# A change to a kernel

A Trainium2 kernel in raw Bass. Each change is traced through the code before it is run; then its result is given, and at the end why.

## The inputs

From the reference program:

~~~python
kernel_name = 'mk_xattn_ffn_d4_seqx_r8_4d8c52'
~~~

The reference program's inputs, by name, type and shape:

~~~text
x: float32 [2, 256, 128]
ctx_1024: float32 [2, 512, 128]
fside_BxS2_0: float32 [2, 512]
L0_xattn_w_out: float32 [128, 128]
L0_xattn_b_out: float32 [128]
L0_ffn_Wg: float32 [128, 8]
L0_ffn_alpha: float32 [8]
L0_ffn_ln_w: float32 [8, 128]
L0_ffn_ln_b: float32 [8, 128]
L0_ffn_fc1_w: float32 [8, 128, 512]
L0_ffn_fc1_b: float32 [8, 512]
L0_ffn_fc2_w: float32 [8, 512, 128]
L0_ffn_fc2_b: float32 [8, 128]
L1_xattn_Wq: float32 [128, 128]
L1_xattn_bq: float32 [128]
L1_xattn_Wk: float32 [128, 128]
L1_xattn_bk: float32 [128]
L1_xattn_Wv: float32 [128, 128]
L1_xattn_bv: float32 [128]
L1_xattn_Wo: float32 [128, 128]
L1_xattn_bo: float32 [128]
L1_ffn_index_b: int32 [256]
L1_ffn_index_t: int32 [256]
L1_ffn_sw1: float32 [64, 128]
L1_ffn_sb1: float32 [64]
L1_ffn_sw2: float32 [64, 128]
L1_ffn_sb2: float32 [64]
L1_ffn_sw3: float32 [128, 64]
L1_ffn_sb3: float32 [128]
L1_ffn_s_ln_g: float32 [64]
L1_ffn_s_ln_b: float32 [64]
L1_ffn_sg_w: float32 [1, 128]
L1_ffn_sg_b: float32 [1]
L1_ffn_eg_w: float32 [8, 128]
L1_ffn_eg_b: float32 [8]
L1_ffn_exp_bias: float32 [8]
L1_ffn_ew1: float32 [8, 64, 128]
L1_ffn_eb1: float32 [8, 64]
L1_ffn_ew2: float32 [8, 64, 128]
L1_ffn_eb2: float32 [8, 64]
L1_ffn_ew3: float32 [8, 128, 64]
L1_ffn_eb3: float32 [8, 128]
L1_ffn_sel_ln_g: float32 [64]
L1_ffn_sel_ln_b: float32 [64]
L2_xattn_Wq: float32 [128, 128]
L2_xattn_Wk: float32 [128, 128]
L2_xattn_Wv: float32 [128, 128]
L2_ffn_clip_x: float32 [1]
L2_ffn_clip_down: float32 [1]
L2_ffn_w_gate: float32 [352, 128]
L2_ffn_w_up: float32 [352, 128]
L2_ffn_w_down: float32 [128, 352]
L3_xattn_Wq: float32 [128, 16, 64]
L3_xattn_bq: float32 [16, 64]
L3_xattn_Wk: float32 [128, 16, 64]
L3_xattn_bk: float32 [16, 64]
L3_xattn_Wv: float32 [128, 16, 64]
L3_xattn_bv: float32 [16, 64]
L3_xattn_Wo: float32 [16, 64, 128]
L3_xattn_bo: float32 [128]
L3_ffn_ln1_w: float32 [128]
L3_ffn_ln2_w: float32 [128]
L3_ffn_wqkv: float32 [192, 128]
L3_ffn_wo: float32 [128, 128]
L3_ffn_gate_w: float32 [8, 128]
L3_ffn_w13: float32 [8, 512, 128]
L3_ffn_w2: float32 [8, 128, 256]
~~~

## The kernel

This version passes the check below. Parts that the changes do not touch are left out, as marked.

~~~python
from contextlib import ExitStack
import numpy as np
import concourse.bass as bass
from concourse import mybir
F32 = mybir.dt.float32
BF16 = mybir.dt.bfloat16
I32 = mybir.dt.int32
U32 = mybir.dt.uint32
ALU = mybir.AluOpType
ACT = mybir.ActivationFunctionType
AX_X = mybir.AxisListType.X
ABSMAX = bass.bass_isa.ReduceOp.absmax
P = 128
NT = 4
T = NT * P
B = 2
SQ = T // B
SK = 512
NK = B * SK
KT = NK // P
H = 16
HD = 8
NPART = 3
PAD = 96
MROW = PAD + 4 * NPART
VW = 32
G = 8
# ... lines 28 to 33 left out
DH3 = 64
# ... lines 35 to 56 left out
def mega_kernel(nc, d, out_dram, stop=99):
    ctx = ExitStack()
    with ctx:
        def sb(name, shape, dt=F32):
            return ctx.enter_context(nc.sbuf_tensor(name, shape, dt))
# ... lines 62 to 75 left out
        REP = sb("REP", [P, 4 * H * PAD], BF16)
        REPv = REP[:, :].rearrange("p (t h r) -> p t h r", t=4, h=H)
        VX = sb("VX", [P, 8192])
# ... lines 79 to 82 left out
        K3 = VX[:, :].rearrange("p (r k) -> p r k", r=8)
        V3 = Kst[:, :, :].rearrange("p h k -> p (h k)").bitcast(F32).rearrange("p (k n) -> p k n", k=KT)
        FC = sb("FC", [P, 8192])
        fc1 = FC[:, 0:4096].rearrange("p (e f) -> p e f", e=E)
        fc2 = FC[:, 4096:8192].rearrange("p (e c n) -> p e c n", e=E, c=4)
        Q3 = FC[:, :].rearrange("p (h t) -> p h t", h=H)
        w13 = FC[:, 0:4096].rearrange("p (e f) -> p e f", e=E)
        w2e = FC[:, 4096:6144].rearrange("p (e c n) -> p e c n", e=E, c=2)
        W3 = REP[:, :].bitcast(F32).rearrange("p (m n) -> p m n", m=3)
        OT3 = REP[:, 0:4096].bitcast(F32).rearrange("p (r q) -> p r q", r=8)
        PR = sb("PR", [P, 8192])
# ... lines 94 to 115 left out
        V4 = FC[:, 7168:7680].rearrange("p (t h w) -> p t h w", t=NT, h=KV3)
# ... lines 117 to 131 left out
        OT3b = [OT3, scr[:, :].rearrange("p (r q) -> p r q", r=8)]
        parts = sb("parts", [P, NPART, SK + SQ], BF16)
        rest = sb("rest", [P, T])
        ctxT = sb("ctxT", [P, NK])
# ... lines 136 to 143 left out
        rstd = sb("rstd", [P, 64])
        mxs = sb("mxs", [P, 2, 2, 4])
# ... lines 146 to 156 stand in the diff
        i8 = sb("i8", [P, NT, E], U32)
        i8f = sb("i8f", [P, NT, E])
# ... lines 159 to 166 left out
        def bank(b, n=1):
            return ps[:, b:b + n, :].rearrange("p b n -> p (b n)")
        def bankb(b):
            return ps[:, b, :].bitcast(BF16)
        names = """ld_const ld_x ld_ctxT ld_ctx ld_cols ld_rows ld_sel ld_wa ld_wb ld_fc1 ld_fc2
            ld_w12 ld_w3s ld_b12 ld_w2 ld_wd ld_w3 ld_idx ld_w13 ld_w2e
            dve_done pool_done act_done setup_dve setup_pool
# ... lines 174 to 182 left out
            wscale_ready wq_ready wq_turned wq_read ax_ready ax_all scales_ready clip_ready clip_exp xq_ready xq_turned
            xqT_ready g2_ready sg_ready h2_ready hq_ready y2_ready y2_read y2_turned
            k3_ready k3_act v3_ready v3_act v3_biased q3_ready q3_dve q3_act q3_zero bq3_ready
            s3_ready nm3_ready p3_ready t3_ready pt3_ready pv3_ready sums3_read wide3_ready wide3_used o3_ready
            rope_turned rope_read qkv_ready v4_ready
            stored""".split()
        S = {n: sem(n) for n in names}
# ... lines 190 to 199 left out
        for n, (_, _, heads) in enumerate(tiles):
# ... lines 201 to 215 left out
        def stack_copy(eng, n, tl, h0, nh):
# ... lines 217 to 219 left out
            to = dst[0:PAD, h0:h0 + nh, t * P:(t + 1) * P]
            return eng.tensor_copy(to, src) if eng is nc.vector else eng.copy(to, src)
        def spread(eng, n):
            kind, t, heads = tiles[n]
            j, done = {nc.gpsimd: (0, s.rep_pool), nc.scalar: (1, s.rep_act), nc.vector: (2, s.rep_dve)}[eng]
            at = {"k": P * (t % 4), "q": SK + P * (t % 2), "4": 160 * t + P, "r": 160 * t}[kind]
            eng.wait_ge(s.parts_ready, NPART * PARTS_TILL[n] + j + 1)
            if n >= 4:
                eng.wait_ge(s.rep_turned, lots_till[n - 4])
            v = REPv[:, n % 4, 0:heads, 0:72].rearrange("p h (i j c) -> p h i j c", i=3, j=3)
            to = v[:, :, j, :, :] if kind in "qr" else v[:, :, :, j, :]
            src = parts[:, j, at:at + heads * HD].rearrange("p (h o c) -> p h o c", h=heads, o=1)\
                .to_broadcast([P, heads, 3, HD])
            i = eng.copy(to, src) if eng is nc.scalar else eng.tensor_copy(to, src)
            i.then_inc(done, 1)
        def spread_and_stack(eng, to_spread, to_stack):
# ... lines 236 to 242 left out
            for n in to_spread:
                spread(eng, n)
# ... lines 245 to 249 left out
        N3 = 2 * H * B
# ... lines 251 to 256 stand in the diff
            return g, u // 2, u % 2, h0 + u // 2, b
# ... lines 258 to 269 left out
        def _(sp):
# ... lines 271 to 278 left out
            sp.dma_start(ctxT[:, :], d["ctxT"]).then_inc(s.ld_ctxT, 16)
# ... lines 280 to 290 left out
            if stop > 2:
                sp.wait_ge(s.rep_turned, lots_till[PHASE_TILES[1][-1]])
                sp.dma_start(W3, d["w3"]).then_inc(s.ld_w3, 16)
            if stop > 7:
                sp.wait_ge(s.pv3_ready, G)
# ... lines 296 to 304 left out
        def _(pool):
            chain = [0]
            def link(ins):
                chain[0] += 1
                ins.then_inc(s.pool_done, 1)
                pool.wait_ge(s.pool_done, chain[0])
            pool.memset(nhalf[:, :], -0.5).then_inc(s.setup_pool, 1)
            pool.memset(VX[:, 0:4096], 0.0).then_inc(s.setup_pool, 1)
            pool.wait_ge(s.setup_pool, 2)
            pool.memset(Vaug[:, :, :, HD:HD + 1], 1.0).then_inc(s.setup_pool, 1)
# ... lines 315 to 321 left out
            spread(pool, 0)
            spread(pool, 1)
# ... lines 324 to 334 stand in the diff
                spread(pool, n)
# ... lines 336 to 346 left out
            def quantise(dst, src, inv, tmp):
# ... lines 348 to 353 stand in the diff
                rstd_of(5)
            if stop >= 6:
# ... lines 356 to 362 left out
                for i in range(2):
# ... lines 364 to 377 stand in the diff
            if stop >= 8:
                pool.wait_ge(s.proj_ready, 3)
                pool.memset(REP[:, :].bitcast(F32), 0.0).then_inc(s.setup_pool, 1)
                rstd_of(8)
                rstd_of(9)
                for n in PHASE_TILES[2]:
                    spread(pool, n)
                rstd_of(10)
        @block.scalar
        def _(act):
# ... lines 388 to 395 left out
            def attention(a):
                scale = SCALES[a]
                for step in range(G + 5):
                    g = step - 2
                    n_units = (UNIT[a + 1] - UNIT[a]) // G
                    for part in range(2):
                        if 0 <= g < G:
                            for u in range(part * n_units // 2, (part + 1) * n_units // 2):
# ... lines 404 to 408 left out
                                act.activation(PRg[:, g % 2, u * 1024:u * 1024 + width],
                                               bank(3 + 2 * (n % 2), 2)[:, 0:width], ACT.Exp,
                                               scale=scale).then_inc(s.p_ready, 1)
                        if part == 0 and 0 <= step - 1 < G:
# ... lines 413 to 416 left out
                            act.copy(Qst[PAD:MROW, h0:h0 + 4, b * SQ:(b + 1) * SQ],
                                     bankb(2)[0:12, 0:SQ].unsqueeze(1).to_broadcast([12, 4, SQ]))\
                               .then_inc(s.mrow_ready, 1)
                    if 0 <= step - 3 < G:
                        m = groups(a, step - 3)
                        act.wait_ge(s.pv_ready, m + 1)
                        if groups(a, step - 3) >= 2:
# ... lines 424 to 429 stand in the diff
                        act.wait_ge(s.nm3_ready, i + 1)
                        if i >= 8:
                            act.wait_ge(s.t3_ready, i - 7)
                        act.activation(P3[:, i % 8, :], bank(S_BANKS[i % 3]), ACT.Exp,
# ... lines 434 to 436 left out
                    if j >= 0:
                        g, c, qt, _, _ = unit3(j)
# ... lines 439 to 441 left out
                        to = PRg[:, g % 2, c * 1024:(c + 1) * 1024].rearrange("p (k q) -> p k q", k=4)
                        act.copy(to[:, :, qt * P:(qt + 1) * P],
# ... lines 444 to 446 left out
                act.copy(OT[:, :], bank(0)).then_inc(s.onatT_ready, 1)
# ... lines 448 to 453 stand in the diff
                act.wait_ge(s.ld_cols, 16)
                ln_out(1)
                act.wait_ge(s.gate_diff, 1)
                act.activation(gt[:, :, 1], gt[:, :, 0], ACT.Exp).then_inc(s.gate_exp, 1)
# ... lines 458 to 466 left out
            if stop >= 3:
# ... lines 468 to 473 stand in the diff
                ln_out(4)
                act.wait_ge(s.logit_ready, 2)
                act.wait_ge(s.gate_diff, 2)
                act.activation(comb[:, :, :], lg[:, :, :], ACT.Exp, scale=-1.0).then_inc(s.gate_exp, 1)
                act.wait_ge(s.gate_diff, 3)
                act.activation(gt[:, :, 1], gt[:, :, 0], ACT.Exp).then_inc(s.gate_exp, 1)
                for t in range(NT):
                    act.wait_ge(s.hh_ready, t + 1)
                    act.activation(SL[:, t, :, :], HH[:, t, :, 0:H1], ACT.Silu).then_inc(s.silu_ready, 1)
                def values3(n0, n1):
                    for n in range(n0, n1):
                        k, half = n // 2, n % 2
                        act.wait_ge(s.v3_ready, n + 1)
                        act.copy(V3[:, k, half * 512:(half + 1) * 512], bank(n % 3)).then_inc(s.v3_act, 1)
# ... lines 488 to 494 left out
                        .then_inc(s.zT_act, 1)
# ... lines 496 to 502 stand in the diff
                ln_out(5)
                act.wait_ge(s.ld_rows, 16)
                act.activation(qs[:, 8:10], RB["clip"], ACT.Exp, scale=-1.0).then_inc(s.clip_exp, 1)
                for t in range(NT):
                    if t == 2:
                        keys3(2, 4)
                    act.wait_ge(s.nm2_ready, t + 1)
                    act.activation(P2[:, t, :], bank(t), ACT.Exp, bias=qs[:, 16 + t:17 + t],
                                   accum_out=qs[:, 20 + t:21 + t]).then_inc(s.p2_ready, 1)
                    act.wait_ge(s.p2_turned, t + 1)
# ... lines 513 to 519 stand in the diff
                        i = act.copy(wgT[:, n, :, :].rearrange("p c n -> p (c n)"), bankb(1 + n)[:, 0:3 * P])
                    else:
# ... lines 522 to 527 stand in the diff
                for c in range(3):
                    n = P if c < 2 else I2R
# ... lines 530 to 535 stand in the diff
                for r in range(8):
                    act.wait_ge(s.q3_ready, r + 1)
                    act.activation(Q3[DH3:P, 2 * r + 1, :], bank(4 + r % 2)[DH3:P, :], ACT.Identity,
                                   bias=bq3s[DH3:P, r:r + 1], scale=float(DH3) ** -0.5).then_inc(s.q3_act, 1)
                attention3()
            if stop >= 8:
                ln_out(9)
                act.wait_ge(s.setup_pool, 5)
# ... lines 544 to 548 left out
                act.activation(lg[:, :, 0:E], lg[:, :, 0:E], ACT.Exp).then_inc(s.gate_exp, 1)
                for e in range(E):
                    for c in range(2):
# ... lines 552 to 554 left out
                        act.activation(SG[:, c, :], bank(c), ACT.Silu).then_inc(s.act_ready, 1)
        @block.vector
        def _(dve):
            chain = [0]
            def link(ins):
                chain[0] += 1
                ins.then_inc(s.dve_done, 1)
                dve.wait_ge(s.dve_done, chain[0])
            told = {}
            def signal(ins, name):
                told[name] = told.get(name, 0) + 1
                ins.then_inc(S[name], 1)
                dve.wait_ge(S[name], told[name])
# ... lines 568 to 620 left out
            def attention(a):
                for step in range(G + 4):
# ... lines 623 to 625 left out
                    if 0 <= step - 4 < G:
# ... lines 627 to 629 left out
                        link(dve.reciprocal(rden[:, :, :].unsqueeze(3), o[:, :, :, HD:HD + 1]))
                        b, h0 = group_heads(a, g)
                        to = Onat[:, 2 * b:2 * b + 2, HD * h0:HD * h0 + 4 * HD].rearrange(
                            "p t (c w) -> p t c w", c=4)
                        dve.tensor_tensor(to, o[:, :, :, 0:HD],
                                          rden[:, :, :].unsqueeze(3).to_broadcast([P, 2, 4, HD]), ALU.mult)\
                            .then_inc(s.o_ready, 1)
                    if step < G:
# ... lines 638 to 641 left out
                        to = mp[:, step % 2, :, :, :]
# ... lines 643 to 645 left out
                        link(dve.tensor_scalar(to[:, :, 0, :], m, -1.0, None, ALU.mult))
                        link(dve.scalar_tensor_tensor(out=r, in0=m, scalar=-1.0, in1=to[:, :, 0, :],
                                                      op0=ALU.mult, op1=ALU.subtract))
                        link(dve.tensor_copy(to[:, :, 1, :], r))
                        dve.tensor_tensor(to[:, :, 2, :], r, to[:, :, 1, :], ALU.subtract)\
                            .then_inc(s.m_ready, 1)
            def attention3():
                for i in range(PV3 + 8 * G + 3):
# ... lines 654 to 656 left out
                                          negate=True).then_inc(s.nm3_ready, 1)
# ... lines 658 to 684 stand in the diff
                                      bank(1).rearrange("p (t n) -> p t n", t=NT), ALU.add)
                signal(i, 'x_ready') if last else link(i)
            def add_row(row):
                link(dve.tensor_tensor(x[:, :, :], x[:, :, :],
                                       RB[row].unsqueeze(1).to_broadcast([P, NT, P]), ALU.add))
            def one_hots(n_hot):
                link(dve.tensor_copy(i8f[:, :, :], i8[:, :, :]))
                for j in range(n_hot):
                    i = dve.tensor_tensor(oh[:, j, :, :], C["eidx"].unsqueeze(1).to_broadcast([P, NT, E]),
                                          i8f[:, :, j:j + 1].to_broadcast([P, NT, E]), ALU.is_equal)
# ... lines 695 to 702 left out
            def mix(j0, j1):
                for j, w in ((0, j0), (1, j1)):
                    i = dve.tensor_tensor(oh[:, j, :, :], oh[:, j, :, :],
# ... lines 706 to 711 stand in the diff
            dve.tensor_copy(identb[:, :], C["ident"]).then_inc(s.setup_dve, 1)
            dve.tensor_copy(maskb[:, 0, :], C["mask_n"]).then_inc(s.setup_dve, 1)
            dve.tensor_copy(maskb[:, 1, :], C["mask_t"]).then_inc(s.setup_dve, 1)
            xn_f = xn[:, :, :].rearrange("p t n -> p (t n)")
            for b in range(B):
# ... lines 717 to 724 left out
                split(xn_f[:, b * SQ:(b + 1) * SQ], SK, SQ)
# ... lines 726 to 730 left out
            if stop >= 2:
# ... lines 732 to 738 left out
                signal(dve.tensor_tensor(gt[:, :, 0], v8[:, :, 1], v8[:, :, 0], ALU.subtract), 'gate_diff')
# ... lines 740 to 876 left out
            if stop >= 5:
# ... lines 878 to 886 left out
                dve.tensor_copy(rest[:, :], bank(1)).then_inc(s.q2_read, 1)
# ... lines 888 to 903 left out
            if stop >= 6:
# ... lines 905 to 912 left out
                dve.wait_ge(s.ax_all, 1)
# ... lines 914 to 931 left out
                dve.wait_ge(s.ax_all, 2)
# ... lines 933 to 938 left out
                dve.tensor_scalar(rest[:, :], bank(6), qs[:, 10:11], None, ALU.mult).then_inc(s.y2_read, 1)
                dve.wait_ge(s.y2_turned, 1)
                signal(dve.tensor_tensor(x[:, :, :], x[:, :, :], bank(7).rearrange("p (t n) -> p t n", t=NT),
                                       ALU.add), 'x_ready')
            if stop >= 7:
                signal(dve.tensor_scalar(bq3s[:, :], CB["bq3"], float(DH3) ** -0.5, None, ALU.mult), 'bq3_ready')
                normalise(7)
                for r in range(8):
                    dve.wait_ge(s.q3_ready, r + 1)
                    dve.tensor_scalar(Q3[0:DH3, 2 * r, :], bank(4 + r % 2)[0:DH3, :], float(DH3) ** -0.5,
                                      bq3s[0:DH3, r:r + 1], ALU.mult, ALU.add).then_inc(s.q3_dve, 1)
# ... lines 950 to 952 left out
                signal(dve.tensor_tensor(x[:, :, :], x[:, :, :], bank(1).rearrange("p (t n) -> p t n", t=NT),
                                       ALU.add), 'x_ready')
            if stop >= 8:
                x_f = x[:, :, :].rearrange("p t n -> p (t n)")
                dve.tensor_copy(zT, x_f)
# ... lines 958 to 965 stand in the diff
                for pair in range(2):
                    dve.wait_ge(s.qkv_ready, pair + 1)
                    src = bank(1 + pair)[:, 0:384].rearrange("p (t n) -> p t n", t=2)
                    for j in range(2):
# ... lines 970 to 973 left out
                        cb = cos4[:, t, :].unsqueeze(1).to_broadcast([P, 20, HD])
                        sb_ = sin4[:, t, :].unsqueeze(1).to_broadcast([P, 20, HD])
# ... lines 976 to 978 left out
                        i = dve.tensor_copy(V4[:, t, :, 0:HD],
                                            src[:, j, 160:192].rearrange("p (h c) -> p h c", c=HD))
                signal(i, 'v4_ready')
# ... lines 982 to 984 left out
                dve.wait_ge(s.setup_pool, 5)
# ... lines 986 to 994 left out
                signal(dve.tensor_tensor(lg[:, :, 0:E], lg[:, :, 0:E], gt[:, :, 0:1].to_broadcast([P, NT, E]),
# ... lines 996 to 1020 left out
        def _(pe):
# ... lines 1022 to 1064 left out
            def scores_exp(a, g, part):
# ... lines 1066 to 1068 left out
                for u in range(part * n_units // 4, (part + 1) * n_units // 4):
# ... lines 1070 to 1080 left out
                    elif u == 0:
                        for c in range(0, 4, 2):
                            ok = o[:, c * SQ:(c + 2) * SQ].rearrange("p (c q) -> p c q", c=2)
                            pe.matmul(ok, K4[0:PAD, h0 // 4, b * SQ:b * SQ + P],
                                      Qst[0:PAD, h0 + c:h0 + c + 2, b * SQ:(b + 1) * SQ], start=True, stop=False)
                            for j in range(2):
                                pe.matmul(ok[:, j, :], onesel[0:MROW, c + j, :],
                                          Qst[0:MROW, h0 + c + j, b * SQ:(b + 1) * SQ], start=False, stop=False)
                            i = pe.matmul(ok[:, :, 0:P], identb[:, :],
                                          maskb[:, 1, :].unsqueeze(1).to_broadcast([P, 2, P]),
                                          start=False, stop=True)
                    else:
                        ok = o[:, 0:512].rearrange("p (c q) -> p c q", c=4)
                        pe.matmul(ok, K4[0:PAD, h0 // 4, b * SQ + P:(b + 1) * SQ],
                                  Qst[0:PAD, h0:h0 + 4, b * SQ + P:(b + 1) * SQ], start=True, stop=False)
                        for j in range(4):
                            pe.matmul(ok[:, j, :], onesel[0:MROW, j, :],
                                      Qst[0:MROW, h0 + j, b * SQ + P:(b + 1) * SQ], start=False, stop=False)
                        i = pe.matmul(ok, identb[:, :], maskb[:, 1, :].unsqueeze(1).to_broadcast([P, 4, P]),
                                      start=False, stop=True)
                    i.then_inc(s.st_ready, 1)
            def turn_max(a, g):
# ... lines 1103 to 1107 left out
                if n and (back >= 0 or g == 0):
                    pe.wait_ge(s.o_ready, a * G + back + 1 if g else a * G)
# ... lines 1110 to 1112 left out
                i.then_inc(s.m_turned, 1)
            def probs_values(a, g, chunks):
# ... lines 1115 to 1120 stand in the diff
                o = bank(7)[:, (n % 2) * SQ:(n % 2 + 1) * SQ]
                if a == 2:
                    for c in range(4 if chunks[0] == 0 else 0):
                        pe.matmul(o[32 * c:32 * c + VW, :], V4[:, 2 * b, h0 // 4, :], pr[:, c * SQ:(c + 1) * SQ],
                                  start=True, stop=False)
                    for c in range(4 if chunks[-1] == 3 else 0):
                        i = pe.matmul(o[32 * c:32 * c + VW, P:SQ], V4[:, 2 * b + 1, h0 // 4, :],
                                      pr[:, 1024 + c * P:1024 + (c + 1) * P], start=False, stop=True)
                else:
                    for k in chunks:
                        for c in range(4):
                            i = pe.matmul(o[32 * c:32 * c + VW, :], Vaug[:, 4 * b + k, h0 + c, :],
                                          pr[:, c * 1024 + k * SQ:c * 1024 + (k + 1) * SQ],
# ... lines 1134 to 1136 left out
            def turn_out(a, g):
                n = groups(a, g)
                pe.wait_ge(s.ot_ready, n + 1)
                pe.wait_ge(s.mrow_ready, min(groups(a, g) + 3, (a + 1) * G))
# ... lines 1141 to 1143 left out
                for t in range(2):
                    i = pe.transpose(bank(2)[:, 256 + t * P:256 + (t + 1) * P],
                                     OT[:, m * SQ + t * P:m * SQ + (t + 1) * P], ident)
                i.then_inc(s.ot_turned, 1)
            def attention(a):
                for step in range(G + 4):
                    for part in range(4):
# ... lines 1151 to 1160 left out
            def attention3():
                for i in range(PV3 + 8 * G):
                    if i < N3:
                        _, _, qt, h, b = unit3(i)
# ... lines 1165 to 1167 left out
                        pe.matmul(bank(S_BANKS[i % 3]), Q3[:, h, q0:q0 + P], K3[:, h // 2, b * SK:(b + 1) * SK],
                                  start=True, stop=True).then_inc(s.s3_ready, 1)
                    j = i - LAG
                    if 0 <= j < N3:
# ... lines 1172 to 1174 left out
                        for k in range(4):
                            ins = pe.transpose(bank(T_BANKS[j % 2])[:, k * P:(k + 1) * P],
                                               P3[:, j % 8, k * P:(k + 1) * P], ident)
                        ins.then_inc(s.t3_ready, 1)
                    g, q = divmod(i - PV3, 8)
                    if not 0 <= g < G:
                        continue
                    b, h0 = group_heads(2, g)
                    if q == 0:
                        pe.wait_ge(s.pt3_ready, 8 * (g + 1))
                        pe.wait_ge(s.v3_biased, 4 * (b + 1))
                        if g >= 2:
                            pe.wait_ge(s.o3_ready, g - 1)
                    pr = PRg[:, g % 2, :]
                    r, k = q // 4, q % 4
                    for c in range(2):
                        pv = pe.matmul(bank(O_BANKS[g % 2])[DH3 * c:DH3 * (c + 1), r * SQ:(r + 1) * SQ],
                                       V3[:, 4 * b + k, DH3 * (h0 + 2 * r + c):DH3 * (h0 + 2 * r + c + 1)],
                                       pr[:, (2 * r + c) * 1024 + k * SQ:(2 * r + c) * 1024 + (k + 1) * SQ],
                                       start=(k == 0), stop=(k == 3))
                    if q == 2:
                        pe.wait_ge(s.wide3_ready, g + 1)
                        if g:
# ... lines 1198 to 1204 stand in the diff
                        pv.then_inc(s.pv3_ready, 1)
            def project(n, a, w):
                pe.wait_ge(s.o_ready, (a + 1) * G)
# ... lines 1208 to 1210 left out
                pe.wait_ge(s.onatT_ready, min(n, 2) + 1)
                for t in range(NT):
# ... lines 1213 to 1220 stand in the diff
                                      WD["wo3"][:, r * P:(r + 1) * P], start=(r == 0), stop=(r == 7))
                i.then_inc(s.proj_ready, 1)
            pe.wait_ge(s.setup_dve, 4)
# ... lines 1224 to 1230 stand in the diff
            if stop >= 2:
# ... lines 1232 to 1296 left out
            if stop >= 4:
# ... lines 1298 to 1324 left out
                for n in range(2 * KT):
                    if n >= 3:
                        pe.wait_ge(s.v3_act, n - 2)
                    pe.matmul(bank(n % 3), ctxT[:, (n // 2) * P:(n // 2 + 1) * P],
                              W3[:, 2, (n % 2) * 512:(n % 2 + 1) * 512], start=True, stop=True)\
# ... lines 1330 to 1346 left out
                    i = pe.matmul(o, combT[:, t * P:(t + 1) * P], b9s[:, :], start=False, stop=True)
                i.then_inc(s.y_ready, 1)
# ... lines 1349 to 1357 stand in the diff
                for n in range(2):
                    pe.matmul(bank(6 + n), WD["wk2"], ctxT[:, n * 512:(n + 1) * 512], start=True, stop=True)\
                        .then_inc(s.kv2_ready, 1)
                for n in range(2):
                    pe.wait_ge(s.kv2_read, n + 1)
                    for k in range(4):
                        i = pe.matmul(bank(6 + n)[:, k * P:(k + 1) * P], ctxT[:, (4 * n + k) * P:(4 * n + k + 1) * P],
# ... lines 1365 to 1367 left out
                keys3(0, 2)
# ... lines 1369 to 1373 left out
                for t in range(NT):
                    pe.matmul(bank(t), rest[:, t * P:(t + 1) * P], KT2[:, (t // 2) * SK:(t // 2 + 1) * SK],
                              start=True, stop=True).then_inc(s.s2_ready, 1)
                keys3(2, 4)
                for t in range(NT):
                    pe.wait_ge(s.k3_act, t + 1)
# ... lines 1380 to 1383 left out
                for t in range(NT):
                    pe.wait_ge(s.pt2_ready, t + 1)
                    for k in range(4):
                        i = pe.matmul(bank(0)[:, t * P:(t + 1) * P], PT2[:, t, k, :], V2[:, 4 * (t // 2) + k, :],
# ... lines 1388 to 1394 stand in the diff
                        i = pe.transpose(bankb(1 + m)[:, c * P:(c + 1) * P], wq2i[:, m, c, :], identb[:, :])
                    i.then_inc(s.wq_turned, 1)
                for c in range(3):
# ... lines 1398 to 1415 stand in the diff
                    i = pe.matmul(bank(6), wdT[0:n, c, :], hqT[0:n, c, :], start=(c == 0), stop=(c == 2))
                i.then_inc(s.y2_ready, 1)
                pe.wait_ge(s.y2_read, 1)
                for t in range(NT):
                    i = pe.transpose(bank(7)[:, t * P:(t + 1) * P], rest[:, t * P:(t + 1) * P], ident)
                i.then_inc(s.y2_turned, 1)
            if stop >= 7:
                turn_xn(7)
                pe.wait_ge(s.lnT_ready, 6)
                for r in range(8):
# ... lines 1426 to 1428 left out
                    pe.matmul(bank(4 + r % 2), W3[:, 0, r * P:(r + 1) * P], lnT[:, :], start=True, stop=True)\
# ... lines 1430 to 1432 left out
                pe.wait_ge(s.q3_zero, H)
# ... lines 1434 to 1565 left out
~~~

## The check

Each version is built for the chip and then run in the instruction-level simulator with its race detector on. The run must end, and the outputs must be finite and agree with the reference within bounds. A version can fail by a data race, a semaphore race, a deadlock, NaN or inf, wrong values, a read of memory that it has not written, or a refusal by the build. The simulator fills memory that was never written with NaN and refuses most reads of bytes that still belong to an earlier tile.

## Change 1, to the kernel above

~~~diff
--- before.py
+++ after.py
@@ -146,11 +146,11 @@
         mr = sb("mr", [P, 8])
         mp = sb("mp", [P, 2, 2, NPART, 4], BF16)
         rden = sb("rden", [P, 2, 4])
-        rden3 = sb("rden3", [P, SQ])
+        warmth = sb("warmth", [P, 2])
         nm3 = sb("nm3", [P, 8])
         sum3 = sb("sum3", [P, 16])
         rsum3 = sb("rsum3", [P, 8])
-        rwide3 = sb("rwide3", [P, 8, 32])
+        rwide3 = sb("rwide3", [P, 8, DH3])
         bq3s = sb("bq3s", [P, 8])
         lg = sb("lg", [P, NT, NU])
         v8 = sb("v8", [P, NT, E])
@@ -251,6 +251,8 @@
         S_BANKS, T_BANKS, O_BANKS = (0, 1, 3), (4, 5), (6, 7)
         LAG = 4
         PV3 = 8 + LAG
+        def k3_bank(n):
+            return 4 + n % 4 if n < 12 else 6 + n % 2
         def unit3(n):
             g, u = n // 8, n % 8
             b, h0 = group_heads(2, g)
@@ -324,11 +326,11 @@
             rstd_of(0)
             for n in range(2, 6):
                 spread(pool, n)
+            for n in range(6, 12):
+                spread(pool, n)
             pool.wait_ge(s.ld_ctx, 16)
             pool.tensor_copy(Vaug[:, :, :, 0:HD], CTXN.rearrange("p k (h c) -> p k h c", h=H))\
                 .then_inc(s.setup_pool, 1)
-            for n in range(6, 12):
-                spread(pool, n)
             for k in range(1, 4):
                 rstd_of(k)
             for n in PHASE_TILES[1]:
@@ -348,6 +350,11 @@
                 link(pool.tensor_scalar(tmp, src, inv, ROUND, ALU.mult, ALU.add))
                 link(pool.tensor_scalar(tmp, tmp, -ROUND, QMAX, ALU.add, ALU.min))
                 return pool.tensor_scalar(dst, tmp, -QMAX - 1.0, None, ALU.max)
+            def clear_q3(heads):
+                for h in heads:
+                    p0 = DH3 * ((h + 1) % 2)
+                    pool.memset(Q3[p0:p0 + DH3, h, :], 0.0).then_inc(s.q3_zero, 1)
+                    pool.wait_ge(s.q3_zero, (h - 6) % H + 1)
             if stop >= 5:
                 bias_values(0)
                 bias_values(1)
@@ -364,14 +371,13 @@
                     pool.wait_ge(s.ax_ready, i + 1)
                     pool.partition_all_reduce(qs[:, 1 + 2 * i:2 + 2 * i], qs[:, 2 * i:2 * i + 1], P, ABSMAX)\
                         .then_inc(s.ax_all, 1)
+                    pool.wait_ge(s.ax_all, i + 1)
                     if i == 0:
+                        clear_q3(range(6, H))
                         bias_values(2)
             if stop >= 7:
                 pool.wait_ge(s.y2_ready, 1)
-                for h in range(H):
-                    p0 = DH3 * ((h + 1) % 2)
-                    pool.memset(Q3[p0:p0 + DH3, h, :], 0.0).then_inc(s.q3_zero, 1)
-                    pool.wait_ge(s.q3_zero, h + 1)
+                clear_q3(range(0, 6))
                 rstd_of(7)
                 for k in range(3, KT):
                     bias_values(k)
@@ -424,6 +430,8 @@
                             act.wait_ge(s.ot_turned, groups(a, step - 3) - 1)
                         act.copy(OT[:, (m % 2) * SQ:(m % 2 + 1) * SQ], bank(7)[:, (m % 2) * SQ:(m % 2 + 1) * SQ])\
                             .then_inc(s.ot_ready, 1)
+            def warm(func):
+                act.activation(warmth[:, 1:2], warmth[:, 0:1], func)
             def attention3():
                 for i in range(N3 + LAG):
                     if i < N3:
@@ -448,6 +456,8 @@
             act.wait_ge(s.setup_dve, 1)
             for b in range(B):
                 spread_and_stack(act, range(6 * b, 6 * b + 6), range(6 * b, 6 * b + 6))
+            warm(ACT.Exp)
+            act.wait_ge(s.setup_pool, 4)
             attention(0)
             onat_out(0)
             if stop >= 2:
@@ -468,6 +478,7 @@
                 ln_out(3)
                 for b in range(B):
                     spread_and_stack(act, range(12 + 6 * b, 18 + 6 * b), range(12 + 6 * b, 18 + 6 * b))
+                warm(ACT.Exp)
                 attention(1)
                 onat_out(1)
             if stop >= 4:
@@ -496,7 +507,7 @@
             def keys3(n0, n1):
                 for n in range(n0, n1):
                     act.wait_ge(s.k3_ready, n + 1)
-                    act.activation(K3[:, n // 2, (n % 2) * 512:(n % 2 + 1) * 512], bank(4 + n % 4),
+                    act.activation(K3[:, n // 2, (n % 2) * 512:(n % 2 + 1) * 512], bank(k3_bank(n)),
                                    ACT.Identity, bias=CB["bk3"][:, n // 2:n // 2 + 1]).then_inc(s.k3_act, 1)
             if stop >= 5:
                 keys3(0, 2)
@@ -513,7 +524,8 @@
                     act.copy(PT2[:, t, :, :].rearrange("p k q -> p (k q)"), bank(4 + t))\
                         .then_inc(s.pt2_ready, 1)
             if stop >= 6:
-                keys3(4, 16)
+                keys3(4, 8)
+                warm(ACT.Silu)
                 for n in range(3):
                     act.wait_ge(s.wq_turned, n + 1)
                     if n < 2:
@@ -522,6 +534,7 @@
                         act.copy(wdT[:, 0:2, :].rearrange("p c n -> p (c n)"), bankb(3)[:, 0:2 * P])
                         i = act.copy(wdT[0:I2R, 2, :], bankb(3)[0:I2R, 2 * P:3 * P])
                     i.then_inc(s.wq_read, 1)
+                keys3(8, 12)
                 act.wait_ge(s.xq_turned, 1)
                 act.copy(xqT[:, :], bankb(0)[:, 0:T]).then_inc(s.xqT_ready, 1)
                 act.wait_ge(s.scales_ready, 1)
@@ -530,6 +543,7 @@
                     act.wait_ge(s.g2_ready, 2 * c + 1)
                     act.activation(SG[0:n, c, :], bank(c)[0:n, :], ACT.Silu, scale=qs[0:n, 28 + c:29 + c])\
                         .then_inc(s.sg_ready, 1)
+                keys3(12, 16)
             if stop >= 7:
                 ln_out(7)
                 act.wait_ge(s.bq3_ready, 1)
@@ -658,27 +672,26 @@
                     g, part = divmod(i - PV3 - 8, 8)
                     if 0 <= g < G and part == 0:
                         dve.wait_ge(s.pv3_ready, g + 1)
-                        if g:
-                            dve.wait_ge(s.o3_ready, g)
-                        signal(dve.tensor_copy(rden3[:, :], bank(2)[:, 256:512]), 'sums3_read')
+                        dve.wait_ge(s.sums3_read, g + 1)
+                        for r in range(2):
+                            ins = dve.tensor_tensor(OT3b[g // 4][:, 2 * (g % 4) + r, :],
+                                                    bank(O_BANKS[g % 2])[:, r * SQ:(r + 1) * SQ],
+                                                    rest[:, r * SQ:(r + 1) * SQ], ALU.mult)
+                        ins.then_inc(s.o3_ready, 1)
+                    g2, q = divmod(i - PV3, 8)
+                    if 0 <= g2 < G and q == 4:
+                        dve.wait_ge(s.wide3_used, g2 + 1)
+                        if g2:
+                            dve.wait_ge(s.o3_ready, g2)
+                        dve.tensor_copy(rest[:, :], bank(2)).then_inc(s.sums3_read, 1)
                     g1, step = divmod(i - 8, 8)
                     if 0 <= g1 < G and step == 2:
                         dve.wait_ge(s.p3_ready, 8 * (g1 + 1))
                         if g1:
                             dve.wait_ge(s.wide3_used, g1)
                         link(dve.reciprocal(rsum3[:, :], sum3[:, 8 * (g1 % 2):8 * (g1 % 2) + 8]))
-                        signal(dve.tensor_copy(rwide3[:, :, :], rsum3[:, :].unsqueeze(2).to_broadcast([P, 8, 32])),
+                        signal(dve.tensor_copy(rwide3[:, :, :], rsum3[:, :].unsqueeze(2).to_broadcast([P, 8, DH3])),
                                'wide3_ready')
-                    if 0 <= g < G and part in (1, 2):
-                        for c in (2 * part - 2, 2 * part - 1):
-                            for half in range(2):
-                                p0 = DH3 * (c % 2) + 32 * half
-                                ins = dve.tensor_tensor(
-                                    OT3b[g // 4][p0:p0 + 32, 2 * (g % 4) + c // 2, :],
-                                    bank(O_BANKS[g % 2])[p0:p0 + 32, (c // 2) * SQ:(c // 2 + 1) * SQ],
-                                    rden3[32 * c:32 * c + 32, :], ALU.mult)
-                        if part == 2:
-                            ins.then_inc(s.o3_ready, 1)
             def project(n, last=True):
                 dve.wait_ge(s.proj_ready, n + 1)
                 i = dve.tensor_tensor(x[:, :, :], x[:, :, :],
@@ -706,6 +719,7 @@
                                           gt[:, :, w:w + 1].to_broadcast([P, NT, E]), ALU.mult)
                 link(i)
                 link(dve.tensor_tensor(comb[:, :, 0:E], oh[:, 0, :, :], oh[:, 1, :, :], ALU.add))
+            dve.memset(warmth[:, :], 0.0)
             dve.memset(REP[:, :].bitcast(F32), 0.0).then_inc(s.setup_dve, 1)
             dve.wait_ge(s.setup_dve, 1)
             dve.wait_ge(s.ld_const, 16)
@@ -958,8 +972,7 @@
                 normalise(8, x)
                 dve.wait_ge(s.xn_ready, 9)
                 rms_normalise(9)
-                dve.memset(V4[:, :, :, :], 0.0)
-                link(dve.memset(rden3[:, 0:1], 0.0))
+                link(dve.memset(V4[:, :, :, :], 0.0))
                 dve.memset(V4[:, :, :, HD:HD + 1], 1.0)
                 cos4 = C["cos"].rearrange("p (t c) -> p t c", t=NT)
                 sin4 = C["sin"].rearrange("p (t c) -> p t c", t=NT)
@@ -1115,6 +1128,8 @@
                 n = groups(a, g)
                 b, h0 = group_heads(a, g)
                 pe.wait_ge(s.p_ready, UNIT[a] + (g + 1) * ((UNIT[a + 1] - UNIT[a]) // G))
+                if n == 0:
+                    pe.wait_ge(s.setup_pool, 4)
                 pr = PRg[:, g % 2, :]
                 if n >= 1 and chunks[0] == 0:
                     pe.wait_ge(s.ot_ready, n)
@@ -1198,7 +1213,8 @@
                             pe.wait_ge(s.sums3_read, g)
                         for c in range(4):
                             for qt in range(2):
-                                ins = pe.matmul(bank(2)[32 * c:32 * c + 32, 256 + qt * P:256 + (qt + 1) * P],
+                                to = SQ * (c // 2) + P * qt
+                                ins = pe.matmul(bank(2)[DH3 * (c % 2):DH3 * (c % 2 + 1), to:to + P],
                                                 rwide3[:, 2 * c + qt, :], ident, start=True, stop=True)
                         ins.then_inc(s.wide3_used, 1)
                     if q == 7:
@@ -1213,8 +1229,8 @@
                     i = pe.matmul(bank(1)[:, t * P:(t + 1) * P], OT[:, t * P:(t + 1) * P], w, start=True, stop=True)
                 i.then_inc(s.proj_ready, 1)
             def project3():
-                pe.wait_ge(s.o3_ready, G)
-                for t in range(NT):
+                for t in range(NT):
+                    pe.wait_ge(s.o3_ready, G // 2 if t < 2 else G)
                     for r in range(8):
                         i = pe.matmul(bank(1)[:, t * P:(t + 1) * P],
                                       OT3b[t // 2][:, r, (t % 2) * P:(t % 2 + 1) * P],
@@ -1224,7 +1240,6 @@
             stack(PHASE_TILES[0])
             stacked(pe, PHASE_TILES[0][-1])
             pe.wait_ge(s.ld_sel, 32)
-            pe.wait_ge(s.setup_pool, 4)
             attention(0)
             pe.wait_ge(s.ld_wa, 16)
             project(0, 0, WA["wo0"])
@@ -1349,9 +1364,9 @@
             def keys3(n0, n1):
                 for n in range(n0, n1):
                     if n >= 4:
-                        pe.wait_ge(s.k3_act, n - 3)
+                        pe.wait_ge(s.k3_act, n - 3 if n < 14 else n - 1)
                     r, half = n // 2, n % 2
-                    pe.matmul(bank(4 + n % 4), W3[:, 1, r * P:(r + 1) * P], ctxT[:, half * 512:(half + 1) * 512],
+                    pe.matmul(bank(k3_bank(n)), W3[:, 1, r * P:(r + 1) * P], ctxT[:, half * 512:(half + 1) * 512],
                               start=True, stop=True).then_inc(s.k3_ready, 1)
             if stop >= 5:
                 pe.wait_ge(s.combT_ready, 2)
@@ -1388,7 +1403,7 @@
                                       start=(k == 0), stop=(k == 3))
                 i.then_inc(s.y_ready, 1)
             if stop >= 6:
-                keys3(4, 16)
+                keys3(4, 8)
                 pe.wait_ge(s.wq_ready, 1)
                 for m in range(2):
                     for c in range(3):
@@ -1398,18 +1413,21 @@
                     n = P if c < 2 else I2R
                     i = pe.transpose(bankb(3)[0:n, c * P:(c + 1) * P], wd2i[:, c * P:c * P + n], identb[:, :])
                 i.then_inc(s.wq_turned, 1)
+                keys3(8, 12)
                 pe.wait_ge(s.xq_ready, 1)
                 for t in range(NT):
                     i = pe.transpose(bankb(0)[:, t * P:(t + 1) * P], xqi[:, t, :], identb[:, :])
                 i.then_inc(s.xq_turned, 1)
                 pe.wait_ge(s.xqT_ready, 1)
                 pe.wait_ge(s.wq_read, 3)
-                pe.wait_ge(s.k3_act, 16)
+                pe.wait_ge(s.k3_act, 12)
                 for c in range(3):
                     n = P if c < 2 else I2R
                     for m in range(2):
                         pe.matmul(bank(3 * m + c)[0:n, :], wgT[:, m, c, 0:n], xqT[:, :], start=True, stop=True)\
                             .then_inc(s.g2_ready, 1)
+                keys3(12, 16)
+                pe.wait_ge(s.k3_act, 16)
                 pe.wait_ge(s.hq_ready, 1)
                 for c in range(3):
                     n = P if c < 2 else I2R
~~~

### Trace

1. The hunks, in order.
   - Buffers: `rden3` [128,256] F32 goes, `warmth` [128,2] arrives, and `rwide3` widens from 32 to 64 columns.
   - `k3_bank(n)`: banks 4..7 for n<12, then 6 and 7.
   - Pool: spreads 6..11 move ahead of the `Vaug` copy (`setup_pool` 4).
   - Pool: `clear_q3` splits the `Q3` zeroing into heads 6..15 and 0..5, and a wait on `ax_all` is added.
   - Scalar: three `warm` calls, a wait `setup_pool` 4, and `keys3(4,16)` cut in three.
   - Vector: `attention3` takes its sums through `rest`; `warmth` is zeroed; the `V4` zeroing is linked.
   - Tensor: the `setup_pool` wait moves into `probs_values`; the bank 2 layout, the `project3` waits and the `keys3` split change.

2. Space. `rden3` frees 256·4 = 1024 bytes per partition, `rwide3` adds 8·32·4 = 1024, and `warmth` adds 8. Net growth is 8 bytes. No printed use of `rden3` survives outside the removed lines; the left-out lines cannot be searched.

3. `warmth`. Does the read of `warmth[:, 0:1]` have a writer ordered before it? `dve.memset(warmth[:, :], 0.0)` precedes the `REP` memset that increments `setup_dve`, and Scalar waits `setup_dve` 1. The Trainium skill's PSUM page makes Vector's queue strict FIFO, and the signal sits on a later engine instruction, not on a nop. The result goes to column 1, so input and output are disjoint. Between the first and second `warm`, Scalar signals `p_ready`, Tensor waits it, and Scalar then waits `pv_ready`; the writes of column 1 are ordered. Similar round trips precede `warm(ACT.Silu)`. Exp(0) and Silu(0) are finite.

4. Early scores. Printed `setup_pool` increments are nhalf 1, VX 2, ones 3, the `Vaug` copy 4 and the phase 8 REP memset 5, which agrees with the later waits for 5. Who protects what the copy reads and writes, now that Tensor starts scores sooner?
   - Scalar waits `setup_pool` 4 before any `PRg` write, which covers the case that `CTXN` lies under `PR` (its definition is left out).
   - Tensor waits 4 at n == 0 before its first read of `Vaug`. Later groups follow on the same queue.
   - Cycle? Pool's spreads 6..11 need `parts_ready` and `rep_turned`. Tensor's `stack` runs before `attention(0)`, and Scalar's `spread_and_stack` for 0..11 runs before its new wait. Nothing in those spreads needs an exponential, so the wait is met.

5. `clear_q3`. Heads 6..15 give (h−6)%16+1 = 1..10; heads 0..5 give 11..16. The counter reaches 16, which `pe.wait_ge(s.q3_zero, H)` expects. Bytes: `Q3` head h is `FC` columns 512h..512h+511, so the early part touches 3072..8191. Is anything live there? `fc1` and `fc2` belong to the earlier expert phase; `w13`, `w2e` and `V4` come in phase 8. Any phase 6 buffer placed in `FC` is declared in left-out lines, as are the exact `ax_ready` lines. The split at column 3072 cannot be tested further from the printed lines. The `ax_all` wait on Pool is met by Pool's own reduction and delays only Pool.

6. Key banks. n = 8..11 use banks 4..7 with waits `k3_act` 5..8, each exactly the previous user of its bank. Meanwhile the weight transposes use banks 1, 2, 3 and the input transposes bank 0. n = 12 takes bank 6, last used by n = 10; the wait n−3 = 9 alone would be too small. However, `pe.wait_ge(s.k3_act, 12)` stands earlier on Tensor's queue, so n = 10 and n = 11 have been read. n = 14 waits 13 (reader of n = 12) and n = 15 waits 14 (reader of n = 13). The gate matmuls take banks 0..5; banks 4 and 5 held n = 8 and 9, also covered by 12. `bank(6)` for the down projection follows `k3_act` 16.

7. Order of the key pieces on two queues. Tensor: 4..7, weight transposes, 8..11, input transposes, gates, 12..15. Scalar: 4..7, weight copies, 8..11, `xqT`, three Silu, 12..15. The pieces match. Tensor at n = 14 waits for Scalar's n = 12, which follows Silu c = 2; that needs `g2_ready` 5, already issued, and `scales_ready`. Does Vector's `scales_ready` need key 12? The printed part of that path runs through `ax_all` 1; the rest is left out. Nothing printed closes a loop.

8. Sums layout. `rwide3[:, 2 * c + qt, :]` is [128,64], so the product with `ident` fills 64 partitions from 64·(c%2), columns 256·(c//2)+128·qt. Eight products cover all 128 partitions and 512 columns of bank 2, so the full-bank copy reads only fresh values. Every product is start and stop, so the bank-wide clearing of written bits loses no partial sum. The values matmul puts head 2r+c at partitions 64c, columns 256r: the same map. The multiply therefore pairs each head with its own reciprocal. `OT3b` rows 2(g%4)+r agree with the old 2(g%4)+c//2. The multiply takes one PSUM input and one SBUF input, as Vector allows.

9. Vector's schedule in `attention3`, by loop index: reciprocals of g at 10+8g, sums copy at 16+8g, multiply at 20+8g.
   - g = 0: copy at 16 waits `wide3_used` 1 (Tensor 14); multiply at 20 waits `pv3_ready` 1 (Tensor 19) and `sums3_read` 1.
   - g = 3: copy at 40 waits `o3_ready` 3, from the multiply of g = 2 at 36; multiply at 44.
   - g = 7: copy at 72, multiply at 76, inside the limit 12+64+3 = 79.
   The copy's wait orders its overwrite of `rest` after the previous multiply, and `sums3_read` orders the multiply after the copy. Both waits are needed, since the Trainium skill's Vector page says the drain does not make a same-engine read after write safe.

10. Does Tensor ever wait ahead of Vector? At 14+8g it needs `sums3_read` g, from Vector's 8+8g. At 12+8g it needs `o3_ready` g−1, from Vector's 4+8g. Vector's own maxima need scores only up to its own index. For g = 5 these are 54 against 48, and 52 against 44. No cycle. Bank 2 is rewritten only after its copy, and the O banks only after their multiply.

11. `rest` before and after. Tensor's earlier read ends at `y2_turned`, which Vector waits. After the last multiply Vector's next step waits the projection, which waits `o3_ready` 8.

12. `project3`. For t < 2 the wait is 4: groups 0..3 fill `OT3b[0]`. But bank 1 is also a score bank; is its last reader done? Unit 61 is the last there. Tensor waited `pt3_ready` 64 at g = 7, q = 0, and that copy follows the exponential of every unit, which follows Vector's maximum. Bank 1 is free. t ≥ 2 waits 8.

13. `V4`. The zeroing is now itself linked, so the ones written at column HD follow it; the removed `rden3` memset carried only that link.

14. Weighing. The riskiest printed access is the key product into bank 6 at n = 12, closed by `pe.wait_ge(s.k3_act, 12)`; next is the reuse of `rest`, closed by `dve.wait_ge(s.o3_ready, g2)`. What stays open is the early clearing of `FC` 3072..8191, whose other tenants are left out. The forecast is a pass.

Verdict before the run: it passes the check (chance of passing: 80 in 100).

### Result

The version passed the check.

## Why change 1 passed

A near version failed with a data race:

~~~text
RaceCondition: Single-core race (core 0)
WRITE(PR) without proper synchronization with prior op READ(PR) which is Pool instruction #23, but this WRITE is only synchronized with Pool instructions through #22.
Prior Instruction I-123 :  PL TensorCopy wait:S[ld_ctx]>=16 out=[dt.float32@VX_set:[[8192, 128], [32, 128], [1, 8]]] in=[dt.float32@PR_set:[[8192, 128], [1, 1024]]]  update:S[setup_pool]++1
Current Instruction I-403 : ACT Activation wait:S[st_ready]>=1 out=[dt.float32@PR_set:[[8192, 128], [1, 1024]]] in=[dt.float32@ps_set+1536:[[4096, 128], [1, 1024]], 0, 0.08838834764831845, 0] func=ActivationFunctionType.Exp  update:S[p_ready]++1
~~~

From that version to this one (the hunks that bear on the fault; 21 others are left out):

~~~diff
--- before.py
+++ after.py
@@ -449,4 +457,6 @@
             for b in range(B):
                 spread_and_stack(act, range(6 * b, 6 * b + 6), range(6 * b, 6 * b + 6))
+            warm(ACT.Exp)
+            act.wait_ge(s.setup_pool, 4)
             attention(0)
             onat_out(0)
~~~

The change moves Pool's `Vaug` copy behind spreads 6 to 11 and takes `pe.wait_ge(s.setup_pool, 4)` from before `attention(0)` into `probs_values`. In the old kernel that wait also protected Scalar. Tensor issued no score until the copy had incremented `setup_pool` to 4, and Scalar's first exponential waits `st_ready`, so it followed the copy.

With the wait moved, scores and exponentials can start before the copy ends. The message shows why that matters: the Pool TensorCopy I-123 reads `PR_set` columns 0 to 1023, and Scalar's Activation I-403 writes the same 1024 columns. So `CTXN` lies in `PR`. I-403 was ordered only through Pool instruction #22, while the copy is #23.

The rest of the near version is not printed, but its message fits both moves: with Tensor's old wait in place, I-403 would have been ordered after the copy. What it lacked is `act.wait_ge(s.setup_pool, 4)` before Scalar's `attention(0)`. That line orders every later Scalar write into `PRg` after the copy. Tensor's wait at `n == 0` still protects its reads of `Vaug`, but it comes after `p_ready` and so cannot protect the exponential.

The rule comes from the message: an overwrite must be ordered after the earlier read by another engine. The `warm(ACT.Exp)` line in the same hunk holds no wait and no increment, and the 21 other hunks are not printed. The pass of this version is a simulator result.

On a chip. No chip run of this version is shown, and a pass in the simulator leaves that open.

The trace in hindsight. Step 4 decided it: "Scalar waits `setup_pool` 4 before any `PRg` write" is the line that removes the reported race. Step 9 gives too wide a reason: the drain rule it cites covers the `sums3_read` wait, a read after a write, and not the `o3_ready` wait, which orders a write after a read. The message settles step 4's doubt: `CTXN` does lie in `PR`, at columns 0 to 1023. Step 14 ranked the bank 6 key product and `rest` as riskiest and did not name this wait, though the near run shows it was the one that mattered.

The pass also leaves no reported fault from the early clearing of `FC` columns 3072 to 8191 (step 5) or from the `scales_ready` path (step 7). Both rested on left-out lines. So did step 10's account of Vector's maxima.

To carry over. When a wait is moved later on one engine, list the engines that were ordered through it, and check that each write into a buffer still being read is still ordered after that read, by its own wait or through another engine's; here Scalar's wait for `setup_pool` 4 gives that order before it writes `PR`.
